# A change to a kernel

A Trainium2 kernel in raw Bass for eight cores. Each change is traced through the code before it is run; then its result is given, and at the end why.

## The kernel

This version passes the check below. Parts that the changes do not touch are left out, as marked.

~~~python
import contextlib
import numpy as np
import concourse.bass as bass
import concourse.mybir as mybir
from concourse.bass_utils import run_bass_kernel_spmd
F32 = mybir.dt.float32
BF16 = mybir.dt.bfloat16
AF = mybir.ActivationFunctionType
ALU = mybir.AluOpType
AX = mybir.AxisListType
TIL = 128
NT = 32
# ... lines 13 to 15 left out
D = 1024
NEG = -1.0e30
EPS = 1e-5
XWN = 5
class Sig:
    def __init__(self, sem, name, values):
        self.sem = sem
        self.name = name
        self.values = values
        self.count = 0
    def up(self, event, by=1):
        self.count += by
        self.values[(self.name, event)] = self.count
        return self.sem, by
    def up16(self, event):
        return self.up(event, 16)
    def at(self, event):
        return self.sem, self.values.get((self.name, event), 1)
    def now(self):
        return self.sem, self.count
# ... lines 36 to 39 left out
    def wait_ge(self, sem, value):
        if self.met.get(sem.name, 0) < value:
            self.met[sem.name] = value
            self.engine.wait_ge(sem, value)
def chunks4(lo, hi, w=4):
    return [list(range(j, min(hi, j + w))) for j in range(lo, hi, w)]
# ... lines 46 to 59 stand in the diff
class Program:
    def __init__(self, nc, ctx, values):
        self.nc = nc
        E = ctx.enter_context
        def din(name, shape, dt=F32):
# ... lines 65 to 74 stand in the diff
        self.causalT_d = din("causalT", [TIL, TIL])
        self.fpart_d = din("fpart", [TIL, NT])
        self.mask_base_d = din("mask_base", [TIL, 640])
# ... lines 78 to 85 stand in the diff
        self.w_ffn_qkv_d = din("w_ffn_qkv", [2, D, 1536])
        self.w_ffn_wo_d = din("w_ffn_wo", [2, 512, D])
        self.w_ffn_w1_d = din("w_ffn_w1", [2, D, 5460])
        self.w_ffn_w2_d = din("w_ffn_w2", [2, 2730, D])
# ... lines 90 to 103 left out
        self.x1_d = dint("x1_d", [NTOK, D])
        self.y_d = dint("y_d", [NTOK, D])
# ... lines 106 to 119 stand in the diff
        wv_res = self.wv_res = sb("wv_res", [TIL, 8, D], BF16)
        woT_res = self.woT_res = sb("woT_res", [TIL, 8, D], BF16)
# ... lines 122 to 128 left out
        self.o_tok = sb("o_tok", [TIL, D], BF16)
# ... lines 130 to 132 left out
        self.statm = sb("statm", [TIL, 64], F32)
        self.stati = sb("stati", [TIL, 64], F32)
        a_tile = self.a_tile = sb("a_tile", [TIL, 4, D], BF16)
        self.junk = sb("junk", [TIL, D], F32)
        self.cst = sb("cst", [TIL, 4], F32)
        self.ynorm = sb("ynorm", [TIL, D], F32)
# ... lines 139 to 155 stand in the diff
        def flat(t):
            return t[:].rearrange("p a b -> p (a b)")
        self.v_roll = flat(v_blk).rearrange("p (a b) -> p a b", b=512)
        self.kT_roll = flat(ktok_blk).rearrange("p (a b) -> p a b", b=1024)
        self.qT2 = flat(a_tile)[:, 0:2048].rearrange("p (a b) -> p a b", b=512)
        self.qfb = flat(a_tile)[:, 2048:4096].rearrange("p (a b) -> p a b", b=512)
        xflat = xhT[:].rearrange("p a b c -> p (a b c)")
# ... lines 163 to 170 left out
        self.kraw = flat(kT_blk).bitcast(F32).rearrange("p (a b) -> p a b", b=512)
        self.hT_ring = EXT2[:, 0:2064].rearrange("p (a b) -> p a b", b=1032)
# ... lines 173 to 180 stand in the diff
        self.vprev = a_tile[:, 0, :]
        self.kTprev = a_tile[:, 1, :].rearrange("p (a b) -> p a b", b=TIL)
        self.PS_MM = ps("PS_MM", [TIL, 2, 512], F32)
        self.PS_S = ps("PS_S", [TIL, 1024], F32)
        self.PS_O = ps("PS_O", [TIL, 2, 512], F32)
        self.PS_ST = ps("PS_ST", [TIL, 512], F32)
# ... lines 187 to 193 stand in the diff
            return self.wffn_v[:, qq * 512:(qq + 1) * 512]
        return self.wffn2[:, (qq - 16) * 512:(qq - 15) * 512]
# ... lines 196 to 209 left out
def qk_lo(b):
    return 0 if A_BLOCKS[b][0] >= X1_LO else 8
def parity_heads(g):
    return [2 * k + g % 2 for k in range(4 * (g // 2), 4 * (g // 2) + 4)]
# ... lines 214 to 240 stand in the diff
    w.wait_ge(*S["cast_in"].at("ident"))
    e.dma_start(out=p.frow_b, in_=p.frow_d).then_inc(*S["cast_in"].up16("frow"))
    w.wait_ge(*S["cast_in"].at("frow"))
    e.dma_start(out=p.biasq_b, in_=p.b_qkv_d).then_inc(*S["cast_in"].up16("biasq"))
    w.wait_ge(*S["cast_in"].at("biasq"))
    e.dma_start(out=p.biaso_b, in_=p.b_out_d).then_inc(*S["cast_in"].up16("biaso"))
    for a in range(8):
# ... lines 248 to 255 stand in the diff
            if b or ni >= 10:
                w.wait_ge(*S["projected"].at(("A", b, ni - 2) if ni >= qk_lo(b) + 2
                                             else ("A", b - 1, 14 + ni % 2)))
# ... lines 259 to 269 stand in the diff
            d, part = qq // 3, qq % 3
            e.dma_start(out=p.wffn_rhs(d, part),
                        in_=p.w_ffn_qkv_d[l, d * TIL:(d + 1) * TIL, part * 512:(part + 1) * 512]
                        ).then_inc(*S["wres_in"].up16(("B", l, qq)))
        for c in range(4):
            for nh in range(2):
                e.dma_start(out=p.wo_rhs(c, nh),
                            in_=p.w_ffn_wo_d[l, c * TIL:(c + 1) * TIL, nh * 512:(nh + 1) * 512]
                            ).then_inc(*S["wres_in"].up16(("B", l, "o", c, nh)))
        e.dma_start(out=p.mask_base[:], in_=p.mask_base_d).then_inc(*S["cast_in"].up16(("mask", l)))
        for j in range(Q_LO[l], NT):
            if 15 <= j <= 18:
                if j > 15:
# ... lines 283 to 293 stand in the diff
        e.dma_start(out=p.wv_res[:, a, :], in_=p.w_l1v_d[a * TIL:(a + 1) * TIL, :]).then_inc(*S["wres_in"].up16(("E", a)))
    w.wait_ge(*S["cast_in"].now())
    e.dma_start(out=p.mask_base[:, 0:256], in_=p.m1_base_d).then_inc(*S["cast_in"].up16("m1"))
    e.dma_start(out=p.maskcur[:, 0:256], in_=p.m1_sp_d).then_inc(*S["mask_in"].up16("m1"))
    for b in range(len(E_BLOCKS)):
        for ni in range(16):
            ring = ni % 2
            wd = p.w_l1q_d if ni < 8 else p.w_l1k_d
# ... lines 302 to 317 left out
def sync_program(p, e):
    S, w = p.S, Waiter(e)
# ... lines 320 to 322 left out
    def load_x(j, src, tag):
# ... lines 324 to 326 left out
        e.dma_start(out=p.XW[:, j % XWN, :], in_=src[j * TIL:(j + 1) * TIL, :]
                    ).then_inc(*S["x_in%d" % (j % XWN)].up16((tag, j)))
    def store_x(j, dst, tag, ready):
        w.wait_ge(*ready)
# ... lines 331 to 346 stand in the diff
                if j + XWN < NT:
                    load_x(j + XWN, p.xin, "A")
            else:
                w.wait_ge(*S["dve"].at(("A", b, ii, "norm")))
                w.wait_ge(*S["act_stat"].at(("A", b, "sq", ii)))
                e.dma_start(out=p.XW[:, j % XWN, :], in_=p.xin[(j + XWN) * TIL:(j + XWN + 1) * TIL, :]
                            ).then_inc(*S["x_in%d" % (j % XWN)].up16(("A", j + XWN)))
# ... lines 354 to 361 stand in the diff
        src, kv_lo = (p.x1_d, X1_LO) if l == 0 else (p.xl2_d, 12)
        blocks = ffn_attn_blocks(l)
        for bi, tiles in enumerate(blocks):
# ... lines 365 to 370 left out
            for j in tiles:
# ... lines 372 to 376 left out
                else:
# ... lines 378 to 381 left out
                    e.dma_start(out=p.A2W[:, j % 4, :], in_=src[j * TIL:(j + 1) * TIL, :]
                                ).then_inc(*S["a2_in%d" % (j % 4)].up16(("B", l, j)))
            for j in tiles:
                if j >= Q_LO[l]:
                    w.wait_ge(*S["dve"].at(("B", l, j, "y", 1)))
                    e.dma_start(out=p.y_d[j * TIL:(j + 1) * TIL, :], in_=p.ynorm[:]
# ... lines 388 to 453 stand in the diff
        load_x(j, p.x1_d, "D")
# ... lines 455 to 480 left out
    for j in range(OUT_LO, NT):
# ... lines 482 to 484 left out
        if j + XWN < NT:
# ... lines 486 to 491 stand in the diff
        last = e.transpose(out, src(c), p.identb[:])
    return last
def pe_program(p, e):
    S, w = p.S, Waiter(e)
# ... lines 496 to 499 left out
    for b, tiles in enumerate(A_BLOCKS):
        nb = len(tiles)
        cols = nb * TIL
        ring = b % 2
        lo = tiles[0] * TIL
        for ii, j in enumerate(tiles):
# ... lines 506 to 518 left out
        for ni in range(qk_lo(b), 16):
# ... lines 520 to 532 left out
        for ii, j in enumerate(tiles):
# ... lines 534 to 548 left out
        for ii, j in enumerate(tiles):
# ... lines 550 to 572 left out
        for ii, j in enumerate(tiles):
# ... lines 574 to 620 left out
def pe_ffn_attn(p, e, w, l):
    S = p.S
    q_lo = Q_LO[l]
    blocks = ffn_attn_blocks(l)
    kv_lo = blocks[0][0]
# ... lines 626 to 634 left out
    for bi, tiles in enumerate(blocks):
        g = 0
        for ii, j in enumerate(tiles):
# ... lines 638 to 656 left out
        for ii, j in enumerate(tiles):
# ... lines 658 to 669 left out
        for ii, j in enumerate(tiles):
# ... lines 671 to 688 left out
            for h in range(8):
# ... lines 690 to 699 left out
                for t5 in range(5):
                    mm = e.matmul(p.PS_O[:, j % 2, h * 64:(h + 1) * 64], p.PT5[:, t5, :],
# ... lines 702 to 710 left out
            for nh in range(2):
                for c in range(4):
                    mm = e.matmul(p.PS_MM[:, nh, :], p.oT2[:, c, :], p.wo_rhs(c, nh), start=(c == 0), stop=(c == 3))
# ... lines 714 to 763 stand in the diff
    w.wait_ge(*S["wres_in"].at(("E", 7)))
    for b, tiles in enumerate(E_BLOCKS):
        nb = len(tiles)
        cols = nb * TIL
        ring = b % 2
        for ii, j in enumerate(tiles):
# ... lines 770 to 776 left out
        for ni in range(16):
# ... lines 778 to 784 left out
            for d in range(8):
                mm = e.matmul(p.PS_MM[:, ni % 2, 0:cols], p.wqk_buf[:, ni % 2, d, :], p.xhT[:, ring, d, 0:cols],
                              start=(d == 0), stop=(d == 7))
            mm.then_inc(*S["projected"].up(("E", b, ni)))
        for ii, j in enumerate(tiles):
            for nh in range(2):
                w.wait_ge(*S["dve"].at(("E", b, "k", 14 + nh) if ii == 0 else ("E", j - 1, "v", nh)))
                for d in range(8):
                    mm = e.matmul(p.PS_MM[:, nh, :], p.xhT[:, ring, d, ii * TIL:(ii + 1) * TIL],
# ... lines 794 to 798 left out
        for ii, j in enumerate(tiles):
# ... lines 800 to 834 left out
    S = p.S
# ... lines 836 to 863 left out
def act_squares(p, e, w, src, col, ready, event):
    S = p.S
    w.wait_ge(*ready)
    w.wait_ge(*S["act_stat"].now())
    e.activation(p.junk[:, 0:src.shape[-1]], src, AF.Square, bias=0.0, scale=1.0,
                 accum_out=p.stat[:, col:col + 1]).then_inc(*S["act_stat"].up(event))
def act_sqrt(p, e, w, sl, event):
    S = p.S
    w.wait_ge(*S["dve"].at(event + ("var",)))
    e.activation(p.stat2[:, sl], p.stat[:, sl], AF.Sqrt, bias=0.0, scale=1.0
                 ).then_inc(*S["act_stat"].up(event + ("std",)))
def act_copy(p, e, out, src, scale=1.0):
    return e.activation(out, src, AF.Identity, bias=0.0, scale=scale)
def act_program(p, e):
    S, w = p.S, Waiter(e)
    w.wait_ge(*S["dve"].at("init"))
    for b, tiles in enumerate(A_BLOCKS):
        nb = len(tiles)
        cols = nb * TIL
        if b:
            w.wait_ge(*S["dve"].at(("A", tiles[0] - 1, "x1") if qk_lo(b - 1) == 0 else ("A", b - 1, 3, "norm")))
        for ii, j in enumerate(tiles):
            act_squares(p, e, w, p.XW[:, j % XWN, :], ii, S["x_in%d" % (j % XWN)].at(("A", j)), ("A", b, "sq", ii))
        act_sqrt(p, e, w, slice(0, nb), ("A", b))
        for ni in range(qk_lo(b), 8):
# ... lines 889 to 921 left out
    for b, tiles in enumerate(D_BLOCKS):
        for ii, j in enumerate(tiles):
            act_squares(p, e, w, p.A2W[:, j % 4, :], ii, S["a2_in%d" % (j % 4)].at(("D", j)), ("D", b, "sq", ii))
        act_sqrt(p, e, w, slice(0, len(tiles)), ("D", b))
# ... lines 926 to 930 left out
def act_ffn_attn(p, e, w, l):
    S = p.S
    q_lo = Q_LO[l]
    blocks = ffn_attn_blocks(l)
    kv_lo = blocks[0][0]
# ... lines 936 to 945 left out
    for bi, tiles in enumerate(blocks):
        nb = len(tiles)
        for ii, j in enumerate(tiles):
# ... lines 949 to 953 left out
        for side in range(2):
# ... lines 955 to 967 left out
        for ii, j in enumerate(tiles):
# ... lines 969 to 979 left out
            if j > q_lo:
                w.wait_ge(*S["xposed"].at(("B", l, j - 1, "o")))
            for h in range(8):
                act_copy(p, e, p.ob2[:, h * 64:(h + 1) * 64], p.PS_O[:, j % 2, h * 64:(h + 1) * 64],
# ... lines 984 to 1007 stand in the diff
        nb = len(tiles)
        cols = nb * TIL
        for ii, j in enumerate(tiles):
# ... lines 1011 to 1014 left out
        for ii, j in enumerate(tiles):
# ... lines 1016 to 1019 left out
        for ni in range(8):
# ... lines 1021 to 1023 left out
        for ii, j in enumerate(tiles):
# ... lines 1025 to 1039 left out
    S = p.S
    for b, tiles in enumerate(F_BLOCKS):
        if b:
            w.wait_ge(*S["dve"].at(("F", tiles[0] - 1, "x4")))
        for ii, j in enumerate(tiles):
            act_squares(p, e, w, p.XW[:, j % XWN, :], ii, S["x_in%d" % (j % XWN)].at(("F", j)), ("F", b, "sq", ii))
        act_sqrt(p, e, w, slice(0, len(tiles)), ("F", b))
        for ii, j in enumerate(tiles):
# ... lines 1048 to 1060 left out
def dve_var(p, e, w, sl, squares, event):
    V = p.S["dve"]
    e.tensor_scalar(p.statm[:, sl], p.stat2[:, sl], 1.0 / D, 0.0, op0=ALU.mult, op1=ALU.add).then_inc(*V.up(None))
    w.wait_ge(*squares)
    e.tensor_scalar(p.stat[:, sl], p.stat[:, sl], 1.0 / D, 0.0, op0=ALU.mult, op1=ALU.add).then_inc(*V.up(None))
    w.wait_ge(*V.now())
    e.tensor_tensor(p.stat2[:, sl], p.statm[:, sl], p.statm[:, sl], op=ALU.mult).then_inc(*V.up(None))
    w.wait_ge(*V.now())
    e.tensor_tensor(p.stat[:, sl], p.stat[:, sl], p.stat2[:, sl], op=ALU.subtract).then_inc(*V.up(None))
    w.wait_ge(*V.now())
    e.tensor_scalar(p.stat[:, sl], p.stat[:, sl], EPS, 0.0, op0=ALU.add, op1=ALU.add).then_inc(*V.up(event + ("var",)))
    w.wait_ge(*p.S["act_stat"].at(event + ("std",)))
    e.reciprocal(p.stati[:, sl], p.stat2[:, sl]).then_inc(*V.up(event + ("inv",)))
    w.wait_ge(*V.now())
def dve_row_sum(p, e, w, src, col):
    V = p.S["dve"]
    e.reduce_sum(p.stat2[:, col:col + 1].unsqueeze(2), src.unsqueeze(1), axis=AX.X).then_inc(*V.up(None))
def dve_two_halves(p, e, w, squares, event):
    V = p.S["dve"]
# ... lines 1080 to 1090 left out
def dve_spread(p, e, dst, event, n=8):
    V = p.S["dve"]
    for h in range((n + 3) // 4):
        c0, c1 = 4 * h, min(4 * h + 4, n)
        e.tensor_copy(dst(h), p.PS_T[:, c0 * TIL:c1 * TIL].rearrange("p (a b) -> p a b", b=TIL)
                      ).then_inc(*V.up(event))
def dve_program(p, e):
# ... lines 1098 to 1105 stand in the diff
    w.wait_ge(*S["const_in"].at("causalT"))
    for b, tiles in enumerate(A_BLOCKS):
        nb = len(tiles)
        cols = nb * TIL
        ring = b % 2
        for ii, j in enumerate(tiles):
# ... lines 1112 to 1115 left out
        for ii, j in enumerate(tiles):
            e.tensor_scalar(p.a_tile[:, ii, :], p.XW[:, j % XWN, :], p.statm[:, ii:ii + 1], p.stati[:, ii:ii + 1],
                            op0=ALU.subtract, op1=ALU.mult).then_inc(*V.up(("A", b, ii, "norm")))
        for ii, j in enumerate(tiles):
            w.wait_ge(*S["xposed"].at(("A", b, ii, "x")))
            dve_spread(p, e, lambda h: p.xhT[:, ring, 4 * h:4 * h + 4, ii * TIL:(ii + 1) * TIL], ("A", b, ii, "xhT"))
        for ni in range(8, 16):
# ... lines 1123 to 1127 left out
        for ii, j in enumerate(tiles):
# ... lines 1129 to 1141 left out
        for ii, j in enumerate(tiles):
# ... lines 1143 to 1169 left out
    for b, tiles in enumerate(D_BLOCKS):
        for ii, j in enumerate(tiles):
# ... lines 1172 to 1174 left out
        dve_var(p, e, w, slice(0, len(tiles)), S["act_stat"].at(("D", b, "sq", len(tiles) - 1)), ("D", b))
        for ii, j in enumerate(tiles):
# ... lines 1177 to 1187 left out
def dve_ffn_attn(p, e, w, l):
    S, V = p.S, p.S["dve"]
# ... lines 1190 to 1195 stand in the diff
            w.wait_ge(*S["x_in%d" % (j % XWN)].at(("B", l, j)))
            dve_row_sum(p, e, w, p.XW[:, j % XWN, :], 0)
# ... lines 1198 to 1212 left out
    for bi, tiles in enumerate(blocks):
        nb = len(tiles)
# ... lines 1215 to 1220 left out
        for ii, j in enumerate(tiles):
# ... lines 1222 to 1227 left out
        for side in range(2):
# ... lines 1229 to 1260 left out
        for ii, j in enumerate(tiles):
# ... lines 1262 to 1265 left out
        for ii, j in enumerate(tiles):
# ... lines 1267 to 1297 left out
            for nh in range(2):
                w.wait_ge(*S["outproj"].at(("B", l, j, nh)))
                c = slice(nh * 512, (nh + 1) * 512)
                e.scalar_tensor_tensor(p.ynorm[:, c], p.PS_MM[:, nh, :], p.fpart[:, j:j + 1], p.A2W[:, j % 4, c],
                                       op0=ALU.mult, op1=ALU.add).then_inc(*V.up(("B", l, j, "y", nh)))
# ... lines 1303 to 1348 stand in the diff
        nb = len(tiles)
        ring = b % 2
        for ii, j in enumerate(tiles):
            w.wait_ge(*S["x_in%d" % (j % XWN)].at(("E", j)))
# ... lines 1353 to 1355 left out
        for ii, j in enumerate(tiles):
# ... lines 1357 to 1362 left out
        for ni in range(8, 16):
# ... lines 1364 to 1367 left out
        for ii, j in enumerate(tiles):
# ... lines 1369 to 1372 left out
        for ii, j in enumerate(tiles):
# ... lines 1374 to 1409 left out
    S, V = p.S, p.S["dve"]
    for b, tiles in enumerate(F_BLOCKS):
        for ii, j in enumerate(tiles):
# ... lines 1413 to 1415 left out
        dve_var(p, e, w, slice(0, len(tiles)), S["act_stat"].at(("F", b, "sq", len(tiles) - 1)), ("F", b))
        for ii, j in enumerate(tiles):
# ... lines 1418 to 1465 left out
    values = {}
# ... lines 1467 to 1470 left out
    half = np.arange(0, 64, 2, dtype=np.float64)
# ... lines 1472 to 1484 left out
    return np.concatenate([Aq, Bq, Ak, Bk], axis=1).astype(np.float32)
# ... lines 1486 to 1530 left out
def _host_weights(i):
# ... lines 1532 to 1540 left out
    b1a = np.zeros((2, TIL, 22), np.float32)
    b1g = np.zeros((2, TIL, 22), np.float32)
    for cc in range(22):
# ... lines 1544 to 1546 left out
    return dict(
# ... lines 1548 to 1551 left out
        w_ffn_qkv=np.ascontiguousarray(np.asarray(i["L0_ffn_wqkv"], np.float32)),
        w_ffn_wo=np.ascontiguousarray(np.asarray(i["L0_ffn_wo"], np.float32)),
# ... lines 1554 to 1563 stand in the diff
        w_l1_k=np.ascontiguousarray(np.asarray(i["L1_attn_Wk"], np.float32)),
# ... lines 1565 to 1572 left out
def kernel(**inputs):
# ... lines 1574 to 1580 left out
    res = run_bass_kernel_spmd(nc, in_maps, core_ids=list(range(8)))
# ... lines 1582 to 1587 left out
~~~

## The check

Each version is built for the chip and then run in the instruction-level simulator with its race detector on. The run must end, and the outputs must be finite and agree with the reference within bounds. A version can fail by a data race, a semaphore race, a deadlock, NaN or inf, wrong values, a read of memory that it has not written, or a refusal by the build. The simulator fills memory that was never written with NaN and refuses most reads of bytes that still belong to an earlier tile.

## Change 1, to the kernel above

~~~diff
--- before.py
+++ after.py
@@ -46,14 +46,17 @@
 SIGNALS = (
     "xposed", "projected", "scored", "attended", "stated", "outproj",
     "act_evicted", "act_stat", "act_gate",
+    "pool_rstd",
     "dve",
     "x_in0", "x_in1", "x_in2", "x_in3", "x_in4",
     "a2_in0", "a2_in1", "a2_in2", "a2_in3",
     "x_out0", "x_out1", "x_out2", "x_out3", "x_out4",
-    "y_out", "z_out0", "z_out1", "z_out2", "z_out3",
-    "const_in", "cast_in", "table_in", "mask_in", "scale_in",
-    "wqk_in0", "wqk_in1", "wa_in0", "wa_in1", "wg_in0", "wg_in1", "w2_in0", "w2_in1",
-    "wres_in", "stage_in0", "stage_in1", "stage_out0", "stage_out1",
+    "y_out",
+    "const_in", "cast_in", "table_in", "mask_in",
+    "wqk_in0", "wqk_in1", "wres_in",
+    "w1_in0", "w1_in1", "w1_in2", "w1_in3", "w1_in4", "w1_in5", "w2_in",
+    "hs_in0", "hs_in1", "res_in0", "res_in1", "res_in2", "res_in3",
+    "res_out0", "res_out1", "res_out2", "res_out3", "ffn_const_in",
     "result_out0", "result_out1",
     "stage_end",
 )
@@ -65,10 +68,6 @@
             return nc.dram_tensor(name, shape, dt, kind="ExternalInput").ap()
         def dint(name, shape, dt=F32):
             return nc.dram_tensor(name, shape, dt, kind="Internal").ap()
-        def sb(name, shape, dt):
-            return E(nc.sbuf_tensor(name, shape, dt))
-        def ps(name, shape, dt):
-            return E(nc.psum_tensor(name, shape, dt))
         self.xin = din("xin", [NTOK, D])
         self.frow_d = din("frow", [1, NTOK])
         self.ident_d = din("ident", [TIL, TIL])
@@ -78,8 +77,8 @@
         self.mask_sp_d = din("mask_sp", [4, TIL, 640])
         self.tab4_d = din("tab4", [NT, TIL, 256])
         self.qs4_d = din("qs4", [2, TIL, 4, 64])
-        self.gam_d = din("gam", [2, TIL, D])
-        self.bet_d = din("bet", [2, TIL, D])
+        self.gam_d = din("gam", [2, TIL, 8])
+        self.bet_d = din("bet", [2, TIL, 8])
         self.b1a_d = din("b1a", [2, TIL, 22])
         self.b1g_d = din("b1g", [2, TIL, 22])
         self.b2_d = din("b2", [2, 1, D])
@@ -106,14 +105,48 @@
         self.xl2_d = dint("xl2_d", [NTOK, D])
         self.z_d = dint("z_d", [NTOK, D])
         self.x2_d = dint("x2_d", [NTOK, D])
-        self.w1_st = dint("w1_st", [2, D, 5460], BF16)
-        self.w2_st = dint("w2_st", [2, 2730, D], BF16)
+        self.identb = E(nc.sbuf_tensor("identb_s", [TIL, TIL], BF16))
+        self.fpart = E(nc.sbuf_tensor("fpart_s", [TIL, NT], F32))
+        with contextlib.ExitStack() as scope:
+            self.ffn_tensors(scope.enter_context)
+        with contextlib.ExitStack() as scope:
+            self.other_tensors(scope.enter_context)
+        self.S = {n: Sig(E(nc.semaphore(n)), n, values) for n in SIGNALS}
+    def ffn_tensors(self, E):
+        nc = self.nc
+        self.w1 = E(nc.sbuf_tensor("w1", [TIL, 8, 5460], BF16))
+        self.w2 = E(nc.sbuf_tensor("w2", [TIL, 22, D], BF16))
+        self.hT = E(nc.sbuf_tensor("hT", [TIL, 2, 8, 512], BF16))
+        self.pT = E(nc.sbuf_tensor("pT", [TIL, 22, 512], BF16))
+        self.hs = E(nc.sbuf_tensor("hs", [TIL, 2, D], F32))
+        self.xn = E(nc.sbuf_tensor("xn", [TIL, 4, D], BF16))
+        self.res = E(nc.sbuf_tensor("res", [TIL, 4, D], F32))
+        self.gelu = E(nc.sbuf_tensor("gelu", [TIL, 2, 512], F32))
+        self.gam_c = E(nc.sbuf_tensor("gam_c", [TIL, 8], F32))
+        self.bet_c = E(nc.sbuf_tensor("bet_c", [TIL, 8], F32))
+        self.b1a_c = E(nc.sbuf_tensor("b1a_c", [TIL, 22], F32))
+        self.b1g_c = E(nc.sbuf_tensor("b1g_c", [TIL, 22], F32))
+        self.b2_r = E(nc.sbuf_tensor("b2_r", [1, D], BF16))
+        self.ones_r = E(nc.sbuf_tensor("ones_r", [1, TIL], BF16))
+        self.bnst = E(nc.sbuf_tensor("bnst", [TIL, 4, 2, 6], F32))
+        self.mv = E(nc.sbuf_tensor("mv", [TIL, 4, 2], F32))
+        self.minus_half = E(nc.sbuf_tensor("minus_half", [TIL, 1], F32))
+        self.rstd = E(nc.sbuf_tensor("rstd", [TIL, 4], F32))
+        self.PS_A = E(nc.psum_tensor("PS_A", [TIL, 2, 512], F32))
+        self.PS_G = E(nc.psum_tensor("PS_G", [TIL, 2, 512], F32))
+        self.PS_P = E(nc.psum_tensor("PS_P", [TIL, 3, 512], F32))
+        self.PS_X = E(nc.psum_tensor("PS_X", [TIL, 2, 512], BF16))
+    def other_tensors(self, E):
+        nc = self.nc
+        def sb(name, shape, dt):
+            return E(nc.sbuf_tensor(name, shape, dt))
+        def ps(name, shape, dt):
+            return E(nc.psum_tensor(name, shape, dt))
         self.XW = sb("XW", [TIL, XWN, D], F32)
         SMB = sb("SMB", [TIL, NTOK + 4 * D], BF16)
         self.frow_b = SMB[0:1, 0:NTOK]
         self.biasq_b = SMB[0:1, NTOK:NTOK + 3 * D]
         self.biaso_b = SMB[0:1, NTOK + 3 * D:NTOK + 4 * D]
-        self.identb = sb("identb_s", [TIL, TIL], BF16)
         self.causalT = sb("causalT_s", [TIL, TIL], F32)
         xhT = self.xhT = sb("xhT", [TIL, 2, 8, 512], BF16)
         wqk_buf = self.wqk_buf = sb("wqk_buf", [TIL, 2, 8, TIL], BF16)
@@ -139,17 +172,9 @@
         self.A2W = sb("A2W", [TIL, 4, D], F32)
         PTA = sb("PTA", [TIL, 11264], BF16)
         EXT2 = sb("EXT2", [TIL, 4096], BF16)
-        self.w1a_buf = wqk_buf
-        self.w1g_buf = sb("w1g_buf", [TIL, 2, 8, TIL], BF16)
-        self.w2_buf = sb("w2_buf", [TIL, 2, 512], BF16)
         self.mask_base = sb("mask_base_s", [TIL, 640], BF16)
         self.maskcur = sb("maskcur", [TIL, 640], BF16)
         self.qs4 = sb("qs4_s", [TIL, 4, 64], F32)
-        self.gam_cur = sb("gam_cur", [TIL, D], BF16)
-        self.bet_cur = sb("bet_cur", [TIL, D], BF16)
-        self.b1a_col = sb("b1a_col", [TIL, 22], F32)
-        self.b1g_col = sb("b1g_col", [TIL, 22], F32)
-        self.fpart = sb("fpart_s", [TIL, NT], F32)
         self.U_buf = wqk_buf[:, 0, :, :]
         self.V_buf = v_blk[:, 0, :]
         self.gw_buf = wqk_buf[:, 1, :, 0:8]
@@ -173,8 +198,6 @@
         self.PT5 = EXT2[:, 2064:2704].rearrange("p (a b) -> p a b", b=TIL)
         self.ob2 = EXT2[:, 2704:3216]
         self.oT2 = EXT2[:, 3216:3728].rearrange("p (a b) -> p a b", b=TIL)
-        self.pT_g = PTA[:, 0:11264].rearrange("p (a b) -> p a b", b=512)
-        self.hTf = xflat[:, 0:4096].rearrange("p (a b) -> p a b", b=512)
         self.wffn_v = flat(wv_res)
         self.wffn2 = flat(woT_res)
         self.kT1 = flat(v_blk).rearrange("p (a b) -> p a b", b=512)
@@ -187,7 +210,6 @@
         self.PS_T = ps("PS_T", [TIL, 1024], BF16)
         self.quad = [self.PS_MM[:, 0, :], self.PS_MM[:, 1, :],
                      self.PS_S[:, 0:512], self.PS_S[:, 512:1024]]
-        self.S = {n: Sig(E(nc.semaphore(n)), n, values) for n in SIGNALS}
     def wffn_rhs(self, d, part):
         qq = d * 3 + part
         if qq < 16:
@@ -214,27 +236,14 @@
 A_BLOCKS = chunks4(0, NT)
 def ffn_attn_blocks(l):
     return chunks4(X1_LO if l == 0 else 12, NT)
+def ffn_width(cc):
+    return min(TIL, 2730 - cc * TIL)
 def ffn_blocks(l):
-    return chunks4(Q_LO[l], NT)
+    return chunks4(Q_LO[l], NT) if l == 0 else chunks4(15, 23) + chunks4(23, NT, 3)
 Q_LO = (12, OUT_LO)
 D_BLOCKS = chunks4(OUT_LO, NT)
 E_BLOCKS = chunks4(OUT_LO, NT)
 F_BLOCKS = chunks4(OUT_LO, NT)
-def staging(p):
-    out = []
-    for l in range(2):
-        for a in range(8):
-            for part in range(6):
-                s = slice(part * 910, (part + 1) * 910)
-                buf = p.w1g_buf[:, len(out) % 2, :, :].rearrange("p a b -> p (a b)")[:, 0:910]
-                r = slice(a * TIL, (a + 1) * TIL)
-                out.append((p.w_ffn_w1_d[l, r, s], buf, p.w1_st[l, r, s]))
-        for a in range(22):
-            w = 42 if a == 21 else TIL
-            buf = p.w1g_buf[:, len(out) % 2, :, :].rearrange("p a b -> p (a b)")[0:w, 0:1024]
-            r = slice(a * TIL, a * TIL + w)
-            out.append((p.w_ffn_w2_d[l, r, :], buf, p.w2_st[l, r, :]))
-    return out
 def pool_program(p, e):
     S, w = p.S, Waiter(e)
     e.dma_start(out=p.identb[:], in_=p.ident_d).then_inc(*S["cast_in"].up16("ident"))
@@ -248,8 +257,6 @@
         r = slice(a * TIL, (a + 1) * TIL)
         e.dma_start(out=p.wv_res[:, a, :], in_=p.w_qkvT_d[r, 2 * D:3 * D]).then_inc(*S["wres_in"].up16(("A", "v", a)))
         e.dma_start(out=p.woT_res[:, a, :], in_=p.w_outT_d[r, :]).then_inc(*S["wres_in"].up16(("A", "o", a)))
-    pieces = staging(p)
-    n = 0
     for b in range(len(A_BLOCKS)):
         for ni in range(qk_lo(b), 16):
             ring = ni % 2
@@ -259,11 +266,6 @@
             e.dma_start(out=p.wqk_buf[:, ring, :, :],
                         in_=p.w_qkvT_d[:, ni * TIL:(ni + 1) * TIL].rearrange("(a p) b -> p a b", p=TIL)
                         ).then_inc(*S["wqk_in%d" % ring].up16(("A", b, ni)))
-            for src, buf, _ in pieces[n:n + (2 if ni % 3 == 0 else 1)]:
-                if n >= 2:
-                    w.wait_ge(*S["stage_out%d" % (n % 2)].at(n - 2))
-                e.dma_start(out=buf, in_=src).then_inc(*S["stage_in%d" % (n % 2)].up16(n))
-                n += 1
     stage_end(p, w, e, 1)
     for l in range(2):
         for qq in range(24):
@@ -283,11 +285,25 @@
                     w.wait_ge(*S["dve"].at(("B", l, j - 1, "masked", 7)))
                 e.dma_start(out=p.maskcur[:], in_=p.mask_sp_d[j - 15]).then_inc(*S["mask_in"].up16((l, j)))
         stage_end(p, w, e, 2 + 2 * l)
-        e.dma_start(out=p.gam_cur[:], in_=p.gam_d[l]).then_inc(*S["scale_in"].up16(("gam", l)))
-        w.wait_ge(*S["scale_in"].at(("gam", l)))
-        e.dma_start(out=p.bet_cur[:], in_=p.bet_d[l]).then_inc(*S["scale_in"].up16(("bet", l)))
-        w.wait_ge(*S["scale_in"].at(("bet", l)))
-        e.dma_start(out=p.biaso_b, in_=p.b2_d[l]).then_inc(*S["scale_in"].up16(("b2", l)))
+        e.dma_start(out=p.b2_r[:], in_=p.b2_d[l]).then_inc(*S["cast_in"].up16(("b2", l)))
+        for k in range(6):
+            for side in range(2):
+                c0 = k * 512
+                c1 = min(c0 + 512, 2730)
+                e.dma_start(out=p.w1[:, :, side * 2730 + c0:side * 2730 + c1],
+                            in_=p.w_ffn_w1_d[l, :, side * 2730 + c0:side * 2730 + c1]
+                            .rearrange("(a p) n -> p a n", p=TIL)).then_inc(*S["w1_in%d" % k].up16(("C", l, k)))
+        e.dma_start(out=p.w2[:, 0:21, :], in_=p.w_ffn_w2_d[l, 0:21 * TIL, :].rearrange("(a p) n -> p a n", p=TIL)
+                    ).then_inc(*S["w2_in"].up16(None))
+        e.dma_start(out=p.w2[0:42, 21, :], in_=p.w_ffn_w2_d[l, 21 * TIL:2730, :]
+                    ).then_inc(*S["w2_in"].up16(("C", l)))
+        e.memset(p.minus_half[:], -0.5).then_inc(*S["pool_rstd"].up(("C", l)))
+        w.wait_ge(*S["pool_rstd"].at(("C", l)))
+        for tiles in ffn_blocks(l):
+            for ti, j in enumerate(tiles):
+                w.wait_ge(*S["dve"].at(("C", l, j, "var")))
+                e.tensor_tensor(p.rstd[:, ti:ti + 1], p.mv[:, ti, 1:2], p.minus_half[:], op=ALU.pow
+                                ).then_inc(*S["pool_rstd"].up(("C", l, j)))
         stage_end(p, w, e, 3 + 2 * l)
     stage_end(p, w, e, 6)
     for a in range(8):
@@ -331,16 +347,9 @@
         e.dma_start(out=dst[j * TIL:(j + 1) * TIL, :], in_=p.XW[:, j % XWN, :]
                     ).then_inc(*S["x_out%d" % (j % XWN)].up16((tag, j)))
     loaded = set()
-    pieces = staging(p)
-    n = 0
     for j in range(XWN):
         load_x(j, p.xin, "A")
     for b, tiles in enumerate(A_BLOCKS):
-        for ni in range(qk_lo(b), 16):
-            for _, buf, dst in pieces[n:n + (2 if ni % 3 == 0 else 1)]:
-                w.wait_ge(*S["stage_in%d" % (n % 2)].at(n))
-                e.dma_start(out=dst, in_=buf).then_inc(*S["stage_out%d" % (n % 2)].up16(n))
-                n += 1
         for ii, j in enumerate(tiles):
             if j >= X1_LO:
                 store_x(j, p.x1_d, "A", S["dve"].at(("A", j, "x1")))
@@ -354,8 +363,6 @@
                 loaded.add(("A", j + XWN))
     for k in range(XWN):
         w.wait_ge(*S["x_out%d" % k].now())
-    w.wait_ge(*S["stage_out0"].now())
-    w.wait_ge(*S["stage_out1"].now())
     stage_end(p, w, e, 1)
     for l in range(2):
         e.dma_start(out=p.qs4[:], in_=p.qs4_d[l]).then_inc(*S["const_in"].up16(("qs4", l)))
@@ -388,66 +395,7 @@
                                 ).then_inc(*S["y_out"].up16((l, j)))
         w.wait_ge(*S["y_out"].now())
         stage_end(p, w, e, 2 + 2 * l)
-        e.dma_start(out=p.b1a_col[:], in_=p.b1a_d[l]).then_inc(*S["const_in"].up16(("b1a", l)))
-        w.wait_ge(*S["const_in"].at(("b1a", l)))
-        e.dma_start(out=p.b1g_col[:], in_=p.b1g_d[l]).then_inc(*S["const_in"].up16(("b1g", l)))
-        out_d = p.xl2_d if l == 0 else p.z_d
-        q_lo = Q_LO[l]
-        blocks = ffn_blocks(l)
-        for bi, tiles in enumerate(blocks):
-            for ii, j in enumerate(tiles):
-                if j - XWN >= q_lo:
-                    jo = j - XWN
-                    w.wait_ge(*S["dve"].at(("C", l, (jo - q_lo) // 4, 1, (jo - q_lo) % 4, "out")))
-                    if jo + 1 < NT:
-                        w.wait_ge(*S["a2_in%d" % ((jo + 1 - q_lo) % 4)].at(("C", l, jo + 1)))
-                e.dma_start(out=p.XW[:, j % XWN, :], in_=p.y_d[j * TIL:(j + 1) * TIL, :]
-                            ).then_inc(*S["x_in%d" % (j % XWN)].up16(("C", l, j)))
-            for ii, j in enumerate(tiles):
-                w.wait_ge(*S["x_in%d" % (j % XWN)].at(("C", l, j)))
-                if j > q_lo:
-                    w.wait_ge(*S["x_in%d" % ((j - 1) % XWN)].at(("C", l, j - 1)))
-                if bi:
-                    w.wait_ge(*S["z_out%d" % ii].at((l, j - 4)))
-                got = S["a2_in%d" % ii]
-                e.dma_start(out=p.A2W[:, ii, 0:512], in_=p.XW[:, j % XWN, 0:512]
-                            ).then_inc(*got.up16(("C", l, j, 0)))
-                if j == q_lo:
-                    e.dma_start(out=p.A2W[0:1, ii, 512:1024], in_=p.XW[0:1, j % XWN, 512:1024]
-                                ).then_inc(*got.up16(("C", l, j, 1)))
-                else:
-                    e.dma_start(out=p.A2W[0:1, ii, 512:1024], in_=p.XW[127:128, (j - 1) % XWN, 512:1024]
-                                ).then_inc(*got.up16(("C", l, j, 1)))
-                e.dma_start(out=p.A2W[1:128, ii, 512:1024], in_=p.XW[0:127, j % XWN, 512:1024]
-                            ).then_inc(*got.up16(("C", l, j)))
-            for cc in range(22):
-                wd = 42 if cc == 21 else TIL
-                k = cc % 2
-                if bi or cc >= 2:
-                    w.wait_ge(*S["projected"].at(("C", l, bi, cc - 2) if cc >= 2 else ("C", l, bi - 1, 20 + cc)))
-                e.dma_start(out=p.w1a_buf[:, k, :, 0:wd],
-                            in_=p.w1_st[l, :, cc * TIL:cc * TIL + wd].rearrange("(a p) b -> p a b", p=TIL)
-                            ).then_inc(*S["wa_in%d" % k].up16(("C", l, bi, cc)))
-                c2 = 2730 + cc * TIL
-                e.dma_start(out=p.w1g_buf[:, k, :, 0:wd],
-                            in_=p.w1_st[l, :, c2:c2 + wd].rearrange("(a p) b -> p a b", p=TIL)
-                            ).then_inc(*S["wg_in%d" % k].up16(("C", l, bi, cc)))
-            for half in range(2):
-                for cc in range(22):
-                    wd = 42 if cc == 21 else TIL
-                    k = cc % 2
-                    i = half * 22 + cc
-                    if bi or i >= 2:
-                        w.wait_ge(*S["outproj"].at(("C", l, bi, i - 2) if i >= 2 else ("C", l, bi - 1, 42 + i)))
-                    e.dma_start(out=p.w2_buf[0:wd, k, :],
-                                in_=p.w2_st[l, cc * TIL:cc * TIL + wd, half * 512:(half + 1) * 512]
-                                ).then_inc(*S["w2_in%d" % k].up16(("C", l, bi, i)))
-            for ii, j in enumerate(tiles):
-                w.wait_ge(*S["dve"].at(("C", l, bi, 1, ii, "out")))
-                e.dma_start(out=out_d[j * TIL:(j + 1) * TIL, :], in_=p.A2W[:, ii, :]
-                            ).then_inc(*S["z_out%d" % ii].up16((l, j)))
-        for k in range(4):
-            w.wait_ge(*S["z_out%d" % k].now())
+        sync_ffn(p, e, w, l)
         stage_end(p, w, e, 3 + 2 * l)
     loaded.clear()
     def load_d(j):
@@ -486,6 +434,48 @@
             load_x(j + XWN, p.z_d, "F")
     for k in range(XWN):
         w.wait_ge(*S["x_out%d" % k].now())
+def sync_ffn(p, e, w, l):
+    S = p.S
+    blocks = ffn_blocks(l)
+    e.dma_start(out=p.gam_c[:], in_=p.gam_d[l]).then_inc(*S["ffn_const_in"].up16(None))
+    e.dma_start(out=p.bet_c[:], in_=p.bet_d[l]).then_inc(*S["ffn_const_in"].up16(None))
+    e.dma_start(out=p.b1a_c[:], in_=p.b1a_d[l]).then_inc(*S["ffn_const_in"].up16(None))
+    e.dma_start(out=p.b1g_c[:], in_=p.b1g_d[l]).then_inc(*S["ffn_const_in"].up16(("C", l)))
+    out_d = p.xl2_d if l == 0 else p.z_d
+    def load_shifted(j):
+        k = j % 2
+        if j - 2 >= Q_LO[l]:
+            w.wait_ge(*S["dve"].at(("C", l, j - 2, "xn")))
+        r = j * TIL
+        got = S["hs_in%d" % k]
+        e.dma_start(out=p.hs[:, k, 0:512], in_=p.y_d[r:r + TIL, 0:512]).then_inc(*got.up16(None))
+        if j == 12:
+            e.dma_start(out=p.hs[0:1, k, 512:D], in_=p.y_d[r:r + 1, 512:D]).then_inc(*got.up16(None))
+            e.dma_start(out=p.hs[1:TIL, k, 512:D], in_=p.y_d[r:r + TIL - 1, 512:D]
+                        ).then_inc(*got.up16(("C", l, j)))
+        else:
+            e.dma_start(out=p.hs[:, k, 512:D], in_=p.y_d[r - 1:r + TIL - 1, 512:D]).then_inc(*got.up16(("C", l, j)))
+    def load_residual(bi):
+        for ti, j in enumerate(blocks[bi]):
+            if bi:
+                w.wait_ge(*S["res_out%d" % ti].now())
+            e.dma_start(out=p.res[:, ti, :], in_=p.y_d[j * TIL:(j + 1) * TIL, :]
+                        ).then_inc(*S["res_in%d" % ti].up16(("C", l, j)))
+    for j in blocks[0]:
+        load_shifted(j)
+    load_residual(0)
+    for bi, tiles in enumerate(blocks):
+        if bi + 1 < len(blocks):
+            for j in blocks[bi + 1]:
+                load_shifted(j)
+        for ti, j in enumerate(tiles):
+            w.wait_ge(*S["dve"].at(("C", l, j, "out")))
+            e.dma_start(out=out_d[j * TIL:(j + 1) * TIL, :], in_=p.res[:, ti, :]
+                        ).then_inc(*S["res_out%d" % ti].up16(("C", l, j)))
+        if bi + 1 < len(blocks):
+            load_residual(bi + 1)
+    for ti in range(4):
+        w.wait_ge(*S["res_out%d" % ti].now())
 def pe_transposes(p, e, src, n):
     for c in range(n):
         out = p.PS_T[:, c * TIL:(c + 1) * TIL]
@@ -714,50 +704,56 @@
                 mm.then_inc(*S["outproj"].up(("B", l, j, nh)))
 def pe_ffn(p, e, w, l):
     S = p.S
-    w.wait_ge(*S["scale_in"].at(("b2", l)))
-    for bi, tiles in enumerate(ffn_blocks(l)):
-        nb = len(tiles)
-        cols = nb * TIL
-        for ii, j in enumerate(tiles):
-            w.wait_ge(*S["dve"].at(("C", l, j, "h")))
-            if ii:
-                w.wait_ge(*S["dve"].at(("C", l, j - 1, "hT")))
-            pe_transposes(p, e, lambda c: p.o_tok[:, c * TIL:(c + 1) * TIL], 8
-                          ).then_inc(*S["xposed"].up(("C", l, j)))
-        w.wait_ge(*S["dve"].at(("C", l, tiles[-1], "hT")))
-        if bi:
-            for ti in range(4):
-                w.wait_ge(*S["dve"].at(("C", l, bi - 1, 1, ti, "out")))
+    blocks = ffn_blocks(l)
+    def transposes(bi, g):
+        for ti, j in enumerate(blocks[bi]):
+            w.wait_ge(*S["dve"].at(("C", l, j, "xn")))
+        if (bi, g) != (0, 0):
+            w.wait_ge(*S["dve"].at(("C", l, bi, "hT", g - 1) if g else ("C", l, bi - 1, "hT", 3)))
+        for half in range(2):
+            c = 2 * g + half
+            for ti in range(len(blocks[bi])):
+                mm = e.transpose(p.PS_X[:, half, ti * TIL:(ti + 1) * TIL], p.xn[:, ti, c * TIL:(c + 1) * TIL],
+                                 p.identb[:])
+        mm.then_inc(*S["xposed"].up(("C", l, bi, g)))
+    for g in range(4):
+        transposes(0, g)
+    w.wait_ge(*S["cast_in"].at(("b2", l)))
+    unit = 0
+    for bi, tiles in enumerate(blocks):
+        cols = len(tiles) * TIL
+        hT = p.hT[:, bi % 2, :, 0:cols]
+        w.wait_ge(*S["dve"].at(("C", l, bi, "hT", 3)))
         for cc in range(22):
-            wd = 42 if cc == 21 else TIL
-            k = cc % 2
+            wd, k = ffn_width(cc), cc % 2
+            w.wait_ge(*S["w1_in%d" % (cc // 4)].at(("C", l, cc // 4)))
             if cc >= 2:
                 w.wait_ge(*S["dve"].at(("C", l, bi, "p", cc - 2)))
-            w.wait_ge(*S["wa_in%d" % k].at(("C", l, bi, cc)))
-            w.wait_ge(*S["wg_in%d" % k].at(("C", l, bi, cc)))
-            for d in range(8):
-                e.matmul(p.quad[2 + k][0:wd, 0:cols], p.w1g_buf[:, k, d, 0:wd], p.hTf[:, d, 0:cols],
-                         start=(d == 0), stop=(d == 7))
-                mm = e.matmul(p.quad[k][0:wd, 0:cols], p.w1a_buf[:, k, d, 0:wd], p.hTf[:, d, 0:cols],
-                              start=(d == 0), stop=(d == 7))
+            elif bi:
+                w.wait_ge(*S["dve"].at(("C", l, bi - 1, "p", 20 + cc)))
+            for out, c0 in ((p.PS_G, 2730 + cc * TIL), (p.PS_A, cc * TIL)):
+                for d in range(8):
+                    mm = e.matmul(out[0:wd, k, 0:cols], p.w1[:, d, c0:c0 + wd], hT[:, d, :],
+                                  start=(d == 0), stop=(d == 7))
             mm.then_inc(*S["projected"].up(("C", l, bi, cc)))
-        for half in range(2):
-            for cc in range(22):
-                wd = 42 if cc == 21 else TIL
-                k = cc % 2
-                i = half * 22 + cc
-                w.wait_ge(*S["w2_in%d" % k].at(("C", l, bi, i)))
-                if half == 0:
-                    w.wait_ge(*S["dve"].at(("C", l, bi, "p", cc if cc else 21)))
-                for ti in range(nb):
-                    if half == 1 and cc == 0:
-                        w.wait_ge(*S["dve"].at(("C", l, bi, 0, ti, "out")))
-                    mm = e.matmul(p.quad[ti], p.pT_g[0:wd, cc, ti * TIL:(ti + 1) * TIL], p.w2_buf[0:wd, k, :],
-                                  start=(cc == 0), stop=False)
-                mm.then_inc(*S["outproj"].up(("C", l, bi, i)))
-            for ti, j in enumerate(tiles):
-                e.matmul(p.quad[ti], p.frow_b[:, j * TIL:(j + 1) * TIL], p.biaso_b[:, half * 512:(half + 1) * 512],
-                         start=False, stop=True).then_inc(*S["outproj"].up(("C", l, bi, "b", half, ti)))
+            if bi + 1 < len(blocks) and cc >= 18:
+                transposes(bi + 1, cc - 18)
+        w.wait_ge(*S["w2_in"].at(("C", l)))
+        for ti, j in enumerate(tiles):
+            for half in range(2):
+                out = p.PS_P[:, unit % 3, :]
+                if unit >= 3:
+                    w.wait_ge(*S["dve"].at(("C", l, "unit", unit - 3)))
+                cols2 = slice(half * 512, (half + 1) * 512)
+                for cc in range(22):
+                    wd = ffn_width(cc)
+                    if ti == 0 and half == 0:
+                        w.wait_ge(*S["dve"].at(("C", l, bi, "p", cc)))
+                    e.matmul(out, p.pT[0:wd, cc, ti * TIL:(ti + 1) * TIL], p.w2[0:wd, cc, cols2],
+                             start=(cc == 0), stop=False)
+                e.matmul(out, p.ones_r[:], p.b2_r[:, cols2], start=False, stop=True
+                         ).then_inc(*S["outproj"].up(("C", l, "unit", unit)))
+                unit += 1
 def pe_l1_attn(p, e, w):
     S = p.S
     prev = None
@@ -984,24 +980,17 @@
                          p.stati[:, 40 + h:41 + h]).then_inc(*S["act_evicted"].up(("B", l, j, "o", h)))
 def act_ffn(p, e, w, l):
     S = p.S
-    w.wait_ge(*S["const_in"].at(("b1g", l)))
-    for bi, tiles in enumerate(ffn_blocks(l)):
-        nb = len(tiles)
-        cols = nb * TIL
-        if bi:
-            w.wait_ge(*S["dve"].at(("C", l, bi - 1, "p", 21)))
-        for ii, j in enumerate(tiles):
-            act_squares(p, e, w, p.A2W[:, ii, :], ii, S["a2_in%d" % ii].at(("C", l, j)), ("C", l, bi, "sq", ii))
-        act_sqrt(p, e, w, slice(0, nb), ("C", l, bi))
+    blocks = ffn_blocks(l)
+    w.wait_ge(*S["ffn_const_in"].at(("C", l)))
+    for bi, tiles in enumerate(blocks):
+        cols = len(tiles) * TIL
         for cc in range(22):
-            wd = 42 if cc == 21 else TIL
+            wd, k = ffn_width(cc), cc % 2
             w.wait_ge(*S["projected"].at(("C", l, bi, cc)))
-            if cc:
-                w.wait_ge(*S["dve"].at(("C", l, bi, "p", cc - 1)))
-            else:
-                w.wait_ge(*S["dve"].at(("C", l, tiles[-1], "h")))
-            e.activation(p.junk[0:wd, 0:cols], p.quad[2 + cc % 2][0:wd, 0:cols], AF.Gelu,
-                         bias=p.b1g_col[0:wd, cc:cc + 1], scale=1.0).then_inc(*S["act_gate"].up(("C", l, bi, cc)))
+            if bi or cc >= 2:
+                w.wait_ge(*S["dve"].at(("C", l, bi, "p", cc - 2) if cc >= 2 else ("C", l, bi - 1, "p", 20 + cc)))
+            e.activation(p.gelu[0:wd, k, 0:cols], p.PS_G[0:wd, k, 0:cols], AF.Gelu,
+                         bias=p.b1g_c[0:wd, cc:cc + 1], scale=1.0).then_inc(*S["act_gate"].up(("C", l, bi, cc)))
 def act_l1_attn(p, e, w):
     S = p.S
     for b, tiles in enumerate(E_BLOCKS):
@@ -1098,8 +1087,6 @@
     S, w = p.S, Waiter(e)
     V = S["dve"]
     e.memset(p.cst[:, 0:1], 0.125)
-    e.memset(p.hT_ring[:, 0, :], 0.0)
-    e.memset(p.hT_ring[:, 1, :], 0.0)
     e.memset(p.state_acc[:], 0.0)
     e.memset(p.state_sb[:], 0.0).then_inc(*V.up("init"))
     w.wait_ge(*V.now())
@@ -1190,6 +1177,12 @@
     q_lo = Q_LO[l]
     blocks = ffn_attn_blocks(l)
     kv_lo = blocks[0][0]
+    for j in range(q_lo - 4, kv_lo):
+        e.memset(p.kT_roll[:, :, (j % 8) * TIL:(j % 8 + 1) * TIL], 0.0)
+        e.memset(p.v_roll[:, j % 8, :], 0.0)
+    e.memset(p.hT_ring[:, 0, :], 0.0)
+    e.memset(p.hT_ring[:, 1, :], 0.0).then_inc(*V.up(None))
+    w.wait_ge(*V.now())
     w.wait_ge(*S["const_in"].at(("qs4", l)))
     def prep(j):
         if l == 0:
@@ -1303,46 +1296,67 @@
         w.wait_ge(*V.now())
 def dve_ffn(p, e, w, l):
     S, V = p.S, p.S["dve"]
-    w.wait_ge(*S["const_in"].at(("b1g", l)))
-    w.wait_ge(*S["scale_in"].at(("b2", l)))
-    for bi, tiles in enumerate(ffn_blocks(l)):
-        nb = len(tiles)
-        cols = nb * TIL
-        for ii, j in enumerate(tiles):
-            w.wait_ge(*S["a2_in%d" % ii].at(("C", l, j)))
-            dve_row_sum(p, e, w, p.A2W[:, ii, :], ii)
+    blocks = ffn_blocks(l)
+    e.memset(p.ones_r[:], 1.0).then_inc(*V.up(None))
+    w.wait_ge(*S["ffn_const_in"].at(("C", l)))
+    def statistics(j, ti):
+        w.wait_ge(*S["hs_in%d" % (j % 2)].at(("C", l, j)))
+        for half in range(2):
+            e.bn_stats(p.bnst[:, ti, half, :], p.hs[:, j % 2, half * 512:(half + 1) * 512]).then_inc(*V.up(None))
         w.wait_ge(*V.now())
-        dve_var(p, e, w, slice(0, nb), S["act_stat"].at(("C", l, bi, "sq", nb - 1)), ("C", l, bi))
-        for ii, j in enumerate(tiles):
-            w.wait_ge(*V.now())
-            e.tensor_scalar(p.junk[:], p.A2W[:, ii, :], p.statm[:, ii:ii + 1], p.stati[:, ii:ii + 1],
-                            op0=ALU.subtract, op1=ALU.mult).then_inc(*V.up(None))
-            w.wait_ge(*V.now())
-            e.tensor_tensor(p.junk[:], p.junk[:], p.gam_cur[:], op=ALU.mult).then_inc(*V.up(None))
-            w.wait_ge(*V.now())
-            if ii:
-                w.wait_ge(*S["xposed"].at(("C", l, j - 1)))
-            e.tensor_tensor(p.o_tok[:], p.junk[:], p.bet_cur[:], op=ALU.add).then_inc(*V.up(("C", l, j, "h")))
-            w.wait_ge(*S["xposed"].at(("C", l, j)))
-            dve_spread(p, e, lambda h: p.hTf[:, 4 * h:4 * h + 4, ii * TIL:(ii + 1) * TIL], ("C", l, j, "hT"))
+        e.bn_aggr(p.mv[:, ti, :], p.bnst[:, ti, :, :]).then_inc(*V.up(None))
+        w.wait_ge(*V.now())
+        e.tensor_scalar(p.mv[:, ti, 1:2], p.mv[:, ti, 1:2], EPS, 0.0, op0=ALU.add, op1=ALU.add
+                        ).then_inc(*V.up(("C", l, j, "var")))
+    def normalise(j, ti):
+        w.wait_ge(*S["pool_rstd"].at(("C", l, j)))
+        e.tensor_scalar(p.xn[:, ti, :], p.hs[:, j % 2, :], p.mv[:, ti, 0:1], p.rstd[:, ti:ti + 1],
+                        op0=ALU.subtract, op1=ALU.mult).then_inc(*V.up(("C", l, j, "xn")))
+    def spread(bi, g):
+        cols = len(blocks[bi]) * TIL
+        w.wait_ge(*S["xposed"].at(("C", l, bi, g)))
+        for half in range(2):
+            c = 2 * g + half
+            e.tensor_scalar(p.hT[:, bi % 2, c, 0:cols], p.PS_X[:, half, 0:cols], p.gam_c[:, c:c + 1],
+                            p.bet_c[:, c:c + 1], op0=ALU.mult, op1=ALU.add).then_inc(*V.up(("C", l, bi, "hT", g)))
+    def prepare(bi, step):
+        if bi < len(blocks) and step < 3 * len(blocks[bi]):
+            ti = step // 3
+            if step % 3 == 0:
+                statistics(blocks[bi][ti], ti)
+            elif step % 3 == 2:
+                normalise(blocks[bi][ti], ti)
+    for step in range(12):
+        prepare(0, step)
+    for g in range(4):
+        spread(0, g)
+    unit = 0
+    for bi, tiles in enumerate(blocks):
+        cols = len(tiles) * TIL
         for cc in range(22):
-            wd = 42 if cc == 21 else TIL
+            wd, k = ffn_width(cc), cc % 2
             w.wait_ge(*S["act_gate"].at(("C", l, bi, cc)))
-            e.scalar_tensor_tensor(p.pT_g[0:wd, cc, 0:cols], p.quad[cc % 2][0:wd, 0:cols],
-                                   p.b1a_col[0:wd, cc:cc + 1], p.junk[0:wd, 0:cols], op0=ALU.add, op1=ALU.mult
+            w.wait_ge(*S["projected"].at(("C", l, bi, cc)))
+            e.scalar_tensor_tensor(p.pT[0:wd, cc, 0:cols], p.PS_A[0:wd, k, 0:cols], p.b1a_c[0:wd, cc:cc + 1],
+                                   p.gelu[0:wd, k, 0:cols], op0=ALU.add, op1=ALU.mult
                                    ).then_inc(*V.up(("C", l, bi, "p", cc)))
-        for half in range(2):
-            for ti, j in enumerate(tiles):
-                w.wait_ge(*S["outproj"].at(("C", l, bi, "b", half, ti)))
-                w.wait_ge(*S["act_stat"].at(("C", l, bi, "sq", ti)))
+            prepare(bi + 1, cc)
+            if bi + 1 < len(blocks) and cc >= 18:
+                spread(bi + 1, cc - 18)
+        for ti, j in enumerate(tiles):
+            w.wait_ge(*S["res_in%d" % ti].at(("C", l, j)))
+            for half in range(2):
+                w.wait_ge(*S["outproj"].at(("C", l, "unit", unit)))
                 c = slice(half * 512, (half + 1) * 512)
-                e.scalar_tensor_tensor(p.A2W[:, ti, c], p.quad[ti], p.fpart[:, j:j + 1], p.XW[:, j % XWN, c],
-                                       op0=ALU.mult, op1=ALU.add).then_inc(*V.up(("C", l, bi, half, ti, "out")))
-        w.wait_ge(*V.now())
+                e.scalar_tensor_tensor(p.res[:, ti, c], p.PS_P[:, unit % 3, :], p.fpart[:, j:j + 1], p.res[:, ti, c],
+                                       op0=ALU.mult, op1=ALU.add).then_inc(*V.up(("C", l, "unit", unit)))
+                V.up(("C", l, j, "out"), 0)
+                unit += 1
 def dve_l1_attn(p, e, w):
     S, V = p.S, p.S["dve"]
     w.wait_ge(*S["cast_in"].at("m1"))
     w.wait_ge(*S["mask_in"].at("m1"))
+    e.memset(p.cst[:, 0:1], 0.125)
     e.memset(p.a_tile[:, 0:2, :], 0.0).then_inc(*V.up("no_prev"))
     w.wait_ge(*V.now())
     for b, tiles in enumerate(E_BLOCKS):
@@ -1554,10 +1568,8 @@
         w_ffn_w1=np.ascontiguousarray(np.asarray(i["L0_ffn_w1"], np.float32)),
         w_ffn_w2=np.ascontiguousarray(np.asarray(i["L0_ffn_w2"], np.float32)),
         qs4=qs4,
-        gam=np.ascontiguousarray(np.tile(
-            np.asarray(i["L0_ffn_ln_g"], np.float32)[:, None, :], (1, TIL, 1))),
-        bet=np.ascontiguousarray(np.tile(
-            np.asarray(i["L0_ffn_ln_b"], np.float32)[:, None, :], (1, TIL, 1))),
+        gam=np.ascontiguousarray(np.asarray(i["L0_ffn_ln_g"], np.float32).reshape(2, 8, TIL).transpose(0, 2, 1)),
+        bet=np.ascontiguousarray(np.asarray(i["L0_ffn_ln_b"], np.float32).reshape(2, 8, TIL).transpose(0, 2, 1)),
         b1a=b1a, b1g=b1g,
         b2=np.asarray(i["L0_ffn_b2"], np.float32).reshape(2, 1, D),
         w_l1_q=np.ascontiguousarray(np.asarray(i["L1_attn_Wq"], np.float32)),
~~~

### Trace

1. Hunks in order.
 - SIGNALS: drops staging, scale, wa/wg and z_out semaphores; adds pool_rstd, w1_in0–5, w2_in, hs_in, res_in, res_out, ffn_const_in.
 - gam and bet become [2,128,8], one column per 128 features.
 - Allocation: identb and fpart are kept apart; `ffn_tensors` and `other_tensors` each get an ExitStack that closes, so the two sets share SBUF and PSUM.
 - Weight buffers, gam_cur, bet_cur, pT_g and hTf are removed.
 - ffn_blocks(1) becomes [15–18],[19–22],[23–25],[26–28],[29–31].
 - Pool: staging goes; whole w1, w2 and b2 are loaded with a cast, and a pow per tile is added.
 - Sync: staging goes; `sync_ffn` replaces the FFN loads.
 - PE, ACT and DVE FFN programs are rewritten. The DVE memsets of hT_ring, missing kT_roll/v_roll slots and cst move to their stages. Host gam/bet are reshaped.

2. SBUF space of the FFN set, bytes per partition: w1 8·5460·2 = 87360; w2 45056 (132416); hT 16384 (148800); pT 22528 (171328); hs 8192 and xn 8192 (187712); res 16384 (204096); gelu 4096 (208192); four constants 32+32+88+88 (208432); b2_r 2048 (210480); ones_r 256 (210736); bnst 192, mv 32, minus_half 4, rstd 16 (210980). With identb 256 and fpart 128 the total is 211364. The Trainium skill gives about 208 KiB usable, 212992. The margin is about 1,500 bytes; padding each small tensor to 32 bytes adds about 60. It fits unless an unseen reservation is larger.

3. PSUM: PS_A 2, PS_G 2, PS_P 3, and PS_X [2,512] bf16 is 2048 bytes, one bank. The total is eight. The other set is 2+2+2+1+1 = 8. Both fit because the first scope closes before the second opens.

4. Do overlaid sets collide in time? FFN writes begin after `stage_end(p, w, e, 2 + 2 * l)` on Pool and Sync; the other set is used again after `stage_end(..., 3 + 2 * l)`. The body of stage_end is left out. All FFN DMAs are consumed before the end: PE waits on w1_in0..5 through `cc // 4`, on w2_in and on b2; DVE waits on hs_in and res_in; Sync waits on every res_out. No load is left in flight.

5. Which data from the other set must survive an FFN? mask_base, qs4 and wffn are reloaded for each l. hT_ring is rezeroed in dve_ffn_attn. Tiles q_lo−4 to kv_lo−1 of kT_roll and v_roll are now zeroed: for l=1 with q_lo 15 that is tile 11 in slot 3. The memsets precede `w.wait_ge(*V.now())`. cst is rewritten in dve_l1_attn, the m1 masks are reloaded and vprev is zeroed. frow, biases, causalT and state_* are not reloaded; their printed writes belong to phase A. Whether an omitted line in D, E or F reads them is not visible. No printed read after the FFN does so.

6. Is OUT_LO 15? Its definition is left out. `chunks4(15, 23)` and the mask range 15 to 18 agree with 15. With 15, `load_shifted(17)` waits for xn of 15; loads 15 and 16 are the first in each slot. Tile 15 at l=1 now takes its first shifted row from `p.y_d[r - 1...]`, tile 14, written only in layer 0 since Q_LO[0]=12. It is written memory, and ordered by stages. The old code put tile 15's own row 0 there. Does this alter a checked value? Layer 0 always shifts tile 14 into 15, so at a real sequence start the padding would enter in the same way; for a continuing core both versions are a halo approximation. The printed lines do not show that the row matters; a small doubt stays.

7. hs ring, l=0. Sync loads 12, 13, then 14 after xn 12, 15 after xn 13, then residual 0, then 16 after xn 14 and so on. DVE does the first block before its loop with no residual needed, so 14 and 15 follow. During block 0, step 0 handles statistics of 16, step 2 its normalise; 18 waits on xn 16, step 6 waits on hs_in for 18. No cycle. Sync reaches block 2 loads after the block 0 stores and residual 1, all of which precede DVE's block 1. For j=12 there are three DMAs, 48 in total; others add 32, and each reader waits for the full value. A slot's next loads follow xn, so increments of two tiles do not mix.

8. Statistics: two bn_stats, wait, bn_aggr, wait, then mv+EPS with ("var"). Pool waits on var, computes (var+eps)^−0.5 into rstd[:, ti]; DVE waits on pool_rstd before normalise. Can Pool overwrite rstd[ti] early in the next block? Its var wait counts past the earlier xn increment on the same DVE semaphore. Can DVE overwrite mv while Pool reads it? DVE already waited on that Pool result. minus_half is waited for by Pool. All operands are SBUF, as the Trainium skill requires for GpSimd, and each Q7 core stays on its own partitions. The skill does not say whether pow is accepted there; a mild build risk.

9. Transposes and spread. PE group g of block 0 waits on hT g−1; DVE spread(g) waits on xposed g. For block 1, g=0 follows projected cc=18; all xn were made by step 11. DVE runs p(18) then spread(1,0); PE cc=19 waits on p(17), then g=1 waits on hT (1,0). Last: cc=21 with g=3. No cycle, and PS_X never has PE writing while DVE reads. Both halves' increments share one event, whose value is the second. xn reuse: DVE has passed xposed(bi,3) before normalise of the block after. hT[bi%2] reuse for bi+2 follows projected of bi+1, so earlier matmuls, which finish in order, are done.

10. First projection: bank cc%2 of PS_A and PS_G. PE at cc≥2 waits on p(cc−2); at cc 0 and 1 of later blocks on p(bi−1, 20+cc). p follows act_gate, so ACT's read of PS_G is finished too. ACT writes gelu[k] after p(cc−2), or the previous block's 20+cc. Each 512-column output has its own bank, and its group starts with start=(d==0). Last chunk: width 42, columns 2688..2729 and 5418..5459, inside w1. The six pieces end at 2730.

11. Second projection: block 0 has units 0..7 on banks unit%3; unit 3 waits on DVE unit 0. Twenty-two matmuls plus ones×b2 form one group. Chunk 21 reads w2 and pT rows 0:42, both written. ones_r: its memset has an earlier DVE increment, covered by the cumulative p waits. pT of the next block is written after DVE has seen every unit of this block. Block [23–25] gives 6 units, and the counter simply runs on.

12. Residual: res[ti] is loaded after res_out[ti].now(), DVE waits on res_in, updates in place, and `V.up(("C", l, j, "out"), 0)` records the count after the second half's increment (the later assignment wins). Store follows. res3 is untouched in 3-tile blocks; its final wait is already met. The old frow bias factor is covered by the multiplication with fpart if the factor is 0 or 1.

13. Host layout: reshape(2,8,128).transpose(0,2,1) gives gam[p, c] = g[c·128+p], matching transposed rows of hT chunk c. Values agree with the former scale and shift.

14. Weighing: every printed handshake closes. The riskiest new access is the FFN weights written over the other set; the stage_end before them closes it as far as it is printed. Remaining risks, in order: unseen state lost under the overlay, pow or space at build, and the tile 15 halo row. None is shown to fail, so a pass is the forecast.

Verdict before the run: it passes the check (chance of passing: 70 in 100).

### Result

The version passed the check. It also gave the right result on a Trainium2 chip.

## Why change 1 passed

A near version read memory that it had not written, or went out of bounds:

~~~text
RuntimeError: Attempt to read data for sbuf tensor EXT2 (id: 52) accessed memory that's potentially conflicting with
  - res (line 123, 
~~~

From that version to this one:

~~~diff
--- before.py
+++ after.py
@@ -298,7 +298,6 @@
         e.dma_start(out=p.w2[0:42, 21, :], in_=p.w_ffn_w2_d[l, 21 * TIL:2730, :]
                     ).then_inc(*S["w2_in"].up16(("C", l)))
-        if l == 0:
-            e.memset(p.minus_half[:], -0.5).then_inc(*S["pool_rstd"].up("minus_half"))
-            w.wait_ge(*S["pool_rstd"].at("minus_half"))
+        e.memset(p.minus_half[:], -0.5).then_inc(*S["pool_rstd"].up(("C", l)))
+        w.wait_ge(*S["pool_rstd"].at(("C", l)))
         for tiles in ffn_blocks(l):
             for ti, j in enumerate(tiles):
@@ -749,5 +748,5 @@
                 for cc in range(22):
                     wd = ffn_width(cc)
-                    if unit % 8 == 0 or cc == 21:
+                    if ti == 0 and half == 0:
                         w.wait_ge(*S["dve"].at(("C", l, bi, "p", cc)))
                     e.matmul(out, p.pT[0:wd, cc, ti * TIL:(ti + 1) * TIL], p.w2[0:wd, cc, cols2],
@@ -1089,6 +1088,4 @@
     V = S["dve"]
     e.memset(p.cst[:, 0:1], 0.125)
-    e.memset(p.hT_ring[:, 0, :], 0.0)
-    e.memset(p.hT_ring[:, 1, :], 0.0)
     e.memset(p.state_acc[:], 0.0)
     e.memset(p.state_sb[:], 0.0).then_inc(*V.up("init"))
@@ -1181,4 +1178,10 @@
     blocks = ffn_attn_blocks(l)
     kv_lo = blocks[0][0]
+    for j in range(q_lo - 4, kv_lo):
+        e.memset(p.kT_roll[:, :, (j % 8) * TIL:(j % 8 + 1) * TIL], 0.0)
+        e.memset(p.v_roll[:, j % 8, :], 0.0)
+    e.memset(p.hT_ring[:, 0, :], 0.0)
+    e.memset(p.hT_ring[:, 1, :], 0.0).then_inc(*V.up(None))
+    w.wait_ge(*V.now())
     w.wait_ge(*S["const_in"].at(("qs4", l)))
     def prep(j):
@@ -1354,4 +1357,5 @@
     w.wait_ge(*S["cast_in"].at("m1"))
     w.wait_ge(*S["mask_in"].at("m1"))
+    e.memset(p.cst[:, 0:1], 0.125)
     e.memset(p.a_tile[:, 0:2, :], 0.0).then_inc(*V.up("no_prev"))
     w.wait_ge(*V.now())
~~~

The easiest place to break is state that the attention stages assume is still in SBUF after an FFN has used the same bytes. `self.ffn_tensors(...)` and `self.other_tensors(...)` are entered in two scopes that close one after the other, so `res` and `EXT2` can share addresses.

The near version zeroed `hT_ring`, a view of `EXT2`, once in `dve_program` before phase A. The first FFN then writes `res` by DMA and by DVE. When attention runs for l=1, its reads of `EXT2` meet bytes last written as `res`; the printed part of the message names these two tensors. The exact reading instruction is cut off; likely it is a read of the ring's zeroed part.

The passing version does the memsets at the head of `dve_ffn_attn`, once per layer, followed by `w.wait_ge(*V.now())`, so the bytes are rewritten under `EXT2` before use. The same place zeroes slots of `kT_roll` and `v_roll` for tiles `q_lo - 4` to `kv_lo - 1`, and `dve_l1_attn` rewrites `cst`; the same reasoning covers these, but no run isolates them. The rule, that most reads of bytes last belonging to another tensor are refused, comes from the stated check and the message.

The trace in hindsight. The forecast was right. Step 5 decided it: it asked which data must outlive an FFN and named the `hT_ring`, `kT_roll`, `v_roll` and `cst` rewrites. Step 1 is false in one sentence: only the `hT_ring` memsets move; the `cst` memset stays in `dve_program` and is repeated in `dve_l1_attn`, and the `kT_roll` and `v_roll` memsets are new. Step 14 ranks the risks poorly: "The riskiest new access is the FFN weights written over the other set"; the near run shows the later read of `EXT2` over `res`, closed by the memsets. The other numbers recount: 211364 bytes of SBUF, margin about 1,500, eight PSUM banks. Steps 4, 5 and 6 rested on left-out lines: the body of stage_end, unseen readers in D, E and F, and OUT_LO. The pass settles the doubts on space, `ALU.pow` on Pool and lost state for this build; the tile 15 row stayed within the bounds, and the chip result was right too.

To carry over. When two sets of buffers are laid over the same SBUF, list every one-time initialisation in either set and check that it is repeated after the other set's stage and before each later read.
